# A change to a kernel

A Trainium2 kernel in raw Bass. Each change is traced through the code before it is run; then its result is given, and at the end why.

## The inputs

From the reference program:

~~~python
kernel_name = 'mk_flamingo_gated_d2_seqx_r8_8bfa4c'
~~~

The reference program's inputs, by name, type and shape:

~~~text
x: float32 [4, 256, 256]
ctx_512: float32 [4, 256, 64]
g_xattn: float32 [2]
g_ffn: float32 [2]
L0_xattn_W_k: float32 [64, 64]
L0_xattn_b_k: float32 [64]
L0_xattn_ln_gamma: float32 [256]
L0_xattn_ln_beta: float32 [256]
L0_ffn_gate_w: float32 [1024, 256]
L0_ffn_gate_b: float32 [1024]
L0_ffn_val_w: float32 [1024, 256]
L0_ffn_val_b: float32 [1024]
L0_ffn_out_w: float32 [256, 1024]
L0_ffn_out_b: float32 [256]
L1_xattn_Wq: float32 [2048, 256]
L1_xattn_w_kc_q: float32 [16, 128, 192]
L1_xattn_w_kc_kv: float32 [16, 128, 64]
L1_xattn_W_qr: float32 [16, 192, 64]
L1_xattn_W_kr: float32 [16, 64, 64]
L1_xattn_Wo: float32 [256, 2048]
L1_ffn_gating_w: float32 [256, 8]
L1_ffn_w1: float32 [8, 256, 1024]
L1_ffn_b1: float32 [8, 1024]
L1_ffn_w2: float32 [8, 1024, 256]
L1_ffn_b2: float32 [8, 256]
~~~

## The kernel

This version passes the check below. Parts that the changes do not touch are left out, as marked.

~~~python
from contextlib import ExitStack
import numpy as np
import concourse.bass as bass
from concourse import mybir
ALU = mybir.AluOpType
ACT = mybir.ActivationFunctionType
AX = mybir.AxisListType
F32 = mybir.dt.float32
F16 = mybir.dt.float16
BF16 = mybir.dt.bfloat16
U32 = mybir.dt.uint32
P = 128
B, S, D = 4, 256, 256
T = B * S
NT = T // P
TPB = S // P
# ... lines 17 to 20 left out
HALF = DCQ // 2
# ... lines 22 to 26 left out
NE, TOPK, EH = 8, 2, 1024
MH = EH // P
CAP = -(-T * TOPK * 5 // (NE * 4))
SLOTS = NE * CAP
W3 = CAP - 2 * P
# ... lines 32 to 35 left out
TURN = (0, 2, 1, 3)
SPLITS = (8, 12, 16, 32)
def program(nc, A, out):
    ctx = ExitStack()
    with ctx:
        def sb(name, shape, dt=F32):
            return ctx.enter_context(nc.sbuf_tensor(name, shape, dt))
        def sem(name):
            return ctx.enter_context(nc.semaphore(name))
# ... lines 45 to 62 left out
        x_sb = sb("x_sb", [P, NT, D])
        y_sb = sb("y_sb", [P, NT, D])
# ... lines 65 to 73 left out
        tgf = sb("tgf", [P, 2])
        tgx1 = sb("tgx1", [P, 1])
        stats = sb("stats", [P, NT, 6])
        mv = sb("mv", [P, NT, 2])
# ... lines 78 to 80 left out
        rstd = sb("rstd", [P, NT])
# ... lines 82 to 176 left out
        rows_tok = rows_u[:, :, D]
        rows_wt = rows_w.rearrange("p (t c) -> p t c", t=NT)[:, :, D + 1:D + 1 + NE]
# ... lines 179 to 185 left out
        bufT = w3([2, KC * CAP], F16)
        hs = [w3([MH, CAP], F16) for _ in range(2)]
        hr = w3([2, CAP])
# ... lines 189 to 191 left out
        sel = w4([NT, CAP], F16)
        iotac = w4([CAP], F16)
        b2c = zq[:, NG * 2 * 2 * P:NG * 2 * 2 * P + NE * P].rearrange("p (e c) -> p e c", e=NE)
        b1s = sb("b1s", [P, NE * MH])
        b1w = sb("b1w", [P, NE * MH])
        gwt = sb("gwt", [P, KC, NE])
        trib = sb("trib", [P, P], BF16)
        onesb = sb("onesb", [P, P], BF16)
# ... lines 200 to 205 stand in the diff
        v8 = sb("v8", [P, NT, 8])
        i8 = sb("i8", [P, NT, 8], U32)
        idf = sb("idf", [P, NT, TOPK])
        oh = sb("oh", [P, NT, TOPK, NE])
        ohs = sb("ohs", [P, NT, NE], BF16)
        pr = sb("pr", [P, NT, TOPK, NE])
        pos = sb("pos", [P, NT, TOPK])
        base = sb("base", [P, NT, TOPK])
        sl = sb("sl", [P, NT, TOPK])
        sl2 = sb("sl2", [P, NT, TOPK])
        scat = sb("scat", [P, NT * TOPK], U32)
        wsel = sb("wsel", [P, NT, TOPK, NE])
        tokid = sb("tokid", [P, NT], U32)
# ... lines 219 to 222 left out
        ws = sb("ws", [P, NT])
        wn = sb("wn", [P, NT, TOPK])
# ... lines 225 to 227 left out
        d_x, d_c, d_k, d_w, d_gb = [sem(f"d_x{i}") for i in range(2)], sem("d_c"), sem("d_k"), [sem(f"d_w{i}") for i in range(3)], sem("d_gb")
        d_g, d_l, d_i, d_r = sem("d_g"), sem("d_l"), sem("d_i"), sem("d_r")
        d_n, d_m, d_z, d_t = sem("d_n"), [sem(f"d_m{i}") for i in range(2)], sem("d_z"), sem("d_t")
        d_e, d_b, d_zero, d_scat, d_slot = sem("d_e"), sem("d_b"), sem("d_zero"), sem("d_scat"), [sem(f"d_slot{i}") for i in range(2)]
        d_add, d_out = [sem(f"d_add{i}") for i in range(6)], sem("d_out")
        c_dve, c_pool, c_act = sem("c_dve"), sem("c_pool"), sem("c_act")
        s_init = sem("s_init")
        v_st, g_rs = [sem(f"v_st{i}") for i in range(4)], [sem(f"g_rs{i}") for i in range(4)]
        v_u0, v_u1, v_u2, v_ob, g_xb = sem("v_u0"), sem("v_u1"), sem("v_u2"), sem("v_ob"), sem("g_xb")
        s_tanh = sem("s_tanh")
        p_kvT, a_kvT, p_kv, v_kv = sem("p_kvT"), sem("a_kvT"), sem("p_kv"), sem("v_kv")
        v_y0, p_yT0, a_yT0, p_oT, a_oT = sem("v_y0"), sem("p_yT0"), sem("a_yT0"), sem("p_oT"), sem("a_oT")
        p_sim, v_sst, g_srs, v_z, g_z, v_nm0, a_exp0 = (sem("p_sim"), sem("v_sst"), sem("g_srs"), sem("v_z"),
                                                       sem("g_z"), sem("v_nm0"), sem("a_exp0"))
        a_abs, p_abs, v_tern = sem("a_abs"), sem("p_abs"), sem("v_tern")
        v_q, p_qT, a_qT, p_gv, v_gv, a_silu = sem("v_q"), sem("p_qT"), sem("a_qT"), sem("p_gv"), sem("v_gv"), sem("a_silu")
        g_u, v_hq, p_hT, a_hT, p_fo = sem("g_u"), sem("v_hq"), sem("p_hT"), sem("a_hT"), sem("p_fo")
        v_qs2, a_rnd = sem("v_qs2"), sem("a_rnd")
        a_neg, p_set, a_hi, p_lo, a_lo, p_ks, a_ks = (sem("a_neg"), sem("p_set"), sem("a_hi"), sem("p_lo"), sem("a_lo"),
                                                     sem("p_ks"), sem("a_ks"))
        v_y2, p_yT2, a_yT2, v_yT2 = sem("v_y2"), sem("p_yT2"), sem("a_yT2"), sem("v_yT2")
        v_kr, p_kr, a_kr, v_krl = sem("v_kr"), sem("p_kr"), sem("a_kr"), sem("v_krl")
        p_qb, v_t1, v_t2, g_rope = sem("p_qb"), sem("v_t1"), sem("v_t2"), sem("g_rope")
        p_qz, a_qz, v_qz = sem("p_qz"), sem("a_qz"), sem("v_qz")
        p_sc, v_max, a_exp, p_at, a_at, v_at, p_cx = (sem("p_sc"), sem("v_max"), sem("a_exp"), sem("p_at"),
# ... lines 253 to 262 stand in the diff
        UD = 5 * FH // 8
        NCONST = 16 * 7
        SIM_BANK = (0, 1, 3, 4)
        KB = 3 * NG + NH // 2
        KS_BANK = (6, 7, 7, 6, 7, 6, 7, 7)
        Y2_BANK = (6, 7, 6, 7)
        SEL_BANK = ((1, 3), (4, 5))
        def unit(u):
# ... lines 271 to 286 left out
        def routed(n, at):
            return [n // NH - 1] if n >= NH and n % NH == at else []
        def tile_bank(c):
            return bank[(0, 1, 0)[c % QT]]
        def pair_of(b):
            return slice(TPB * b, TPB * b + TPB)
        block = ctx.enter_context(nc.Block())
        @block.sync
        def _(sp):
            for h in range(2):
                sp.dma_start(x_sb[:, 4 * h:4 * h + 4, :], x_v[:, 4 * h:4 * h + 4, :]).then_inc(d_x[h], 16)
# ... lines 298 to 313 left out
            for i in range(SLOTS // (2 * CAP)):
                sp.dma_start(buf_d[2 * CAP * i:2 * CAP * (i + 1), :], A["empty"]).then_inc(d_zero, 16)
# ... lines 316 to 331 left out
            def dispatched(e):
                if e == 0:
                    sp.wait_ge(d_scat, 16 * NT * TOPK)
                elif e >= 2:
                    sp.wait_ge(p_bT, 2 * (e - 1))
                    sp.wait_ge(v_meta, e - 1)
                sp.dma_start(slots_u[:, e % 2, 0:2, :], buf_d[e * CAP:e * CAP + 2 * P, :].rearrange("(a p) c -> p a c", p=P))\
                    .then_inc(d_slot[e % 2], 16)
                sp.dma_start(slots_u[0:W3, e % 2, 2, :], buf_d[e * CAP + 2 * P:(e + 1) * CAP, :]).then_inc(d_slot[e % 2], 16)
                sp.dma_start(slots_u[W3:2 * W3, e % 2, 2, D:D + 1 + NE], buf_d[e * CAP + 2 * P:(e + 1) * CAP, D:D + 1 + NE])\
# ... lines 342 to 344 left out
            for b in range(B):
                if b == B - 1:
                    sp.wait_ge(p_qz, NGB)
                    sp.dma_start(iotac, A["iotac"]).then_inc(d_sel, 16)
# ... lines 349 to 352 left out
                sp.dma_start(out_v[:, pair_of(b), :], x_sb[:, pair_of(b), :]).then_inc(d_out, 16)
# ... lines 354 to 360 left out
        @block.gpsimd
        def _(pool):
            chain = [0]
            def link(ins):
                chain[0] += 1
                ins.then_inc(c_pool, 1)
                pool.wait_ge(c_pool, chain[0])
            nc.gpsimd.memset(onesf[:, :], 1.0).then_inc(s_init, 1)
# ... lines 369 to 375 stand in the diff
            def std(k, b):
                pool.wait_ge(v_st[k], b + 1)
                inv_std(TPB * b, TPB * b + TPB, g_rs[k], mv, vareps, rstd, 1e-5)
            def scale_std(b):
                pool.wait_ge(v_sst, b + 1)
                inv_std(TPB * b, TPB * b + TPB, g_srs, mv2, ve2, rstd2, 1e-6)
            def scale_shift(b):
                pool.wait_ge(v_z, b + 1)
                if b == 0:
                    pool.wait_ge(d_l, 64)
                zz = y_sb[:, TPB * b:TPB * b + TPB, :]
                link(nc.gpsimd.tensor_tensor(zz, zz, gab.unsqueeze(1).broadcast_to([P, TPB, D]), ALU.mult))
                nc.gpsimd.tensor_tensor(zz, zz, beb.unsqueeze(1).broadcast_to([P, TPB, D]), ALU.add)\
                    .then_inc(g_z, 1)
            def add_out_bias(b):
                pool.wait_ge(v_ob, 1)
                pool.wait_ge(v_q, TPB * (b + 1))
                xs = x_sb[:, TPB * b:TPB * b + TPB, :]
                nc.gpsimd.tensor_tensor(xs, xs, ob_b.unsqueeze(1).broadcast_to([P, TPB, D]), ALU.add).then_inc(g_xb, 1)
# ... lines 395 to 419 left out
            pool.wait_ge(d_t, 32)
            def rotate(c):
                pool.wait_ge(v_t2, 2 * c + 2)
                pool.wait_ge(v_t1, c + 1)
                if c >= QT:
                    pool.wait_ge(p_qz, c // QT)
                nc.gpsimd.tensor_tensor(rope[:, c % QT, :], t1[:, c % 2, :], t2[:, c % 2, :], ALU.add)\
# ... lines 427 to 439 stand in the diff
                for i in range(TPB * TOPK * b, TPB * TOPK * (b + 1)):
                    nc.gpsimd.indirect_dma_start(
                        out=buf_d[:, :], out_offset=bass.IndirectOffsetOnAxis(ap=scat[:, i:i + 1], axis=0),
                        in_=rows_u[:, i // TOPK, :], in_offset=None).then_inc(d_scat, 16)
            pool.wait_ge(v_hq, NT)
            pool.wait_ge(p_hT, NT)
            for c in range(2):
                rotate(c)
            std(2, B - 1)
            for c in range(2, 2 * QT):
                rotate(c)
            for n in range(NHB):
                for c in tiles_at(n):
# ... lines 453 to 460 stand in the diff
            route_rows(B - 1)
            route_out(B - 1)
            def add_rows(e, i):
                k = 3 * e + i
                pool.wait_ge(v_oe, k + 1)
                if k == 0:
                    pool.wait_ge(d_out, 16 * B)
# ... lines 468 to 471 left out
                nc.gpsimd.indirect_dma_start(
                    out=rows_out, out_offset=bass.IndirectOffsetOnAxis(ap=tslot[:, e, i:i + 1], axis=0),
                    in_=oe[:, k % 6, 0:d], in_offset=None, compute_op=ALU.add).then_inc(d_add[k % 6], 16)
            for e in range(NE):
                for m in range(MH):
                    n = e * MH + m
                    pool.wait_ge(v_h, n + 1)
                    nc.gpsimd.tensor_tensor(hs[1][:, m, :], hr[:, n % 2, :], hs[0][:, m, :], ALU.subtract)\
# ... lines 480 to 486 left out
        def _(act):
            A_ = nc.scalar.activation
# ... lines 489 to 506 left out
            act.dma_start(spare[:, :], A["spare"]).then_inc(d_c, 16)
            act.dma_start(tokid[:, :], A["tokid"]).then_inc(d_c, 16)
            act.dma_start(side[:, :], A["side"]).then_inc(d_c, 16)
            act.wait_ge(s_init, 4)
            act.wait_ge(d_g, 32)
            A_(tgx[:, :], gx[:, :], ACT.Tanh).then_inc(s_tanh, 1)
            A_(tgf[:, :], gf[:, :], ACT.Tanh).then_inc(s_tanh, 1)
            act.wait_ge(d_l, 64)
            for i in range(2):
                act.wait_ge(p_kvT, i + 1)
                A_(kvT0[0:DC, 512 * i:512 * i + 512], bank[i][0:DC, :], ACT.Identity, bias=bkc[0:DC, :])\
                    .then_inc(a_kvT, 1)
            def rows_turned(b):
                act.wait_ge(p_yT0, b + 1)
                A_(yt_f[:, :, b * S:(b + 1) * S], bank[4 + b % 2].rearrange("p (a b) -> p a b", a=KC), ACT.Copy)\
                    .then_inc(a_yT0, 1)
            def out_turned(b):
# ... lines 524 to 526 left out
                A_(outT[0:DC, b % 2, :], bank[2][0:DC, 0:S], ACT.Copy, scale=1 / 16.0).then_inc(a_oT, 1)
            def weight_mean(i):
                act.wait_ge(d_w[i], 16)
                A_((gtern, vtern, otern)[i].rearrange("p a b -> p (a b)"), wraw[i], ACT.Abs, accum_out=wabs[:, i:i + 1])\
                    .then_inc(a_abs, 1)
            def sim_exp(b):
                act.wait_ge(v_nm0, b + 1)
                for t in (TPB * b, TPB * b + 1):
                    A_(y_sb[:, t, :], y_sb[:, t, :], ACT.Exp, bias=nm0[:, t:t + 1], accum_out=sum0[:, t:t + 1])\
                        .then_inc(a_exp0, 1)
            def unit_high(u):
                act.wait_ge(p_set, u + 1)
                src, dst = unit(u)
                A_(dst[0], src, ACT.Copy, scale=WS).then_inc(a_hi, 1)
            def unit_low(u):
                act.wait_ge(p_lo, u + 1)
                src, dst = unit(u)
                A_(dst[1], src, ACT.Copy, scale=WS).then_inc(a_lo, 1)
# ... lines 545 to 553 left out
            A_(kvr[0], kvdup[:, :, 0, :], ACT.Copy).then_inc(a_kr, 1)
            for i in range(2):
                act.wait_ge(p_kr, i + 1)
                A_(kvt[0][:, 512 * i:512 * i + 512], bank[2 - 2 * i][:, :], ACT.Copy).then_inc(a_kr, 1)
            act.wait_ge(d_r, 80)
            A_(neg16[:, :], ident16[:, :], ACT.Copy, scale=-1.0 / WS).then_inc(a_neg, 1)
# ... lines 560 to 566 left out
            def key_side(u):
                act.wait_ge(p_ks, u + 1)
                A_(zp[:, u, :], bank[KS_BANK[u]][:, 0:2 * P], ACT.Copy).then_inc(a_ks, 1)
            def q_turned(t):
# ... lines 571 to 573 left out
                A_(qT[:, t % 2, :], bank[0][:, 0:P].bitcast(BF16), ACT.Copy).then_inc(a_qT, 1)
            def yth_of(b):
                act.wait_ge(p_yT2, b + 1)
                A_(yth[:, :, b * S:(b + 1) * S], bank[Y2_BANK[b]].rearrange("p (a b) -> p a b", a=KC), ACT.Copy)\
                    .then_inc(a_yT2, 1)
            for s in range(NT + 2):
# ... lines 580 to 586 left out
                if s < NT:
                    act.wait_ge(v_gv, 2 * s + 1)
                    A_(g_sb[:, s % 2, :], g_sb[:, s % 2, :], ACT.Silu).then_inc(a_silu, 1)
                if s >= 2:
                    act.wait_ge(p_hT, s - 1)
                    A_(hqT[:, s % 2, :], bank[5][:, :].bitcast(BF16), ACT.Copy).then_inc(a_hT, 1)
# ... lines 593 to 598 left out
                if 1 <= s <= NT:
                    t = s - 1
                    act.wait_ge(v_qs2, t + 1)
                    A_(v_sb[:, t % 2, :], v_sb[:, t % 2, :], ACT.Identity, bias=magic[:, :], scale=qs2[:, t:t + 1])\
# ... lines 603 to 609 left out
            def qz_high(g):
# ... lines 611 to 613 left out
                A_(qz[0][:, g % 2, :].rearrange("p (a b) -> p a b", a=2), qz_ps, ACT.Copy).then_inc(a_qz, 1)
            def exps(n):
# ... lines 616 to 621 left out
                for st in range(TPB):
                    A_(e_sb[:, n % 2, st * S:(st + 1) * S], bank[3 + n % 2][:, st * S:(st + 1) * S], ACT.Exp,
                       bias=nmax[:, n % 2, st:st + 1], accum_out=esum[:, g % 2, st, TURN[h]:TURN[h] + 1]).then_inc(a_exp, 1)
            def at_high(n):
# ... lines 626 to 628 left out
                A_(at[0][:, n % 2, :], bank[5][:, :], ACT.Copy).then_inc(a_at, 1)
            def ct_high(g):
# ... lines 631 to 633 left out
                A_(ct[0], bank[2][:, :], ACT.Copy).then_inc(a_ct, 1)
            def split_high(k):
                e, q = k // 4, k % 4
                act.wait_ge(d_e, 32 * (e + 1))
                if e >= 2:
                    act.wait_ge(p_oe, 3 * (e - 1))
                A_(we[q // 2][0][:, e % 2, (q % 2) * EH:(q % 2 + 1) * EH],
                   eraw[:, q // 2, (q % 2) * EH:(q % 2 + 1) * EH], ACT.Copy, scale=WS).then_inc(a_we, 1)
            def route_turned(b):
                act.wait_ge(p_yT3, b + 1)
                if b >= 1:
# ... lines 645 to 652 stand in the diff
            for n in range(NHB):
                g, h = n // G, n % G
                for b in routed(n, 10):
                    route_exp(b)
                if n % 2 == 0:
                    exps(n + 1)
                at_high(n)
                if n % 2 == 1 and n + 1 < NHB:
                    exps(n + 1)
                if h == 1 and g + 1 < NGB:
                    qz_high(g + 1)
                if h == 2 and g >= 1:
# ... lines 665 to 670 stand in the diff
            route_turned(B - 1)
            route_exp(B - 1)
            def rows_high(e):
                act.wait_ge(p_bT, 2 * e + 1)
                if e >= 1:
                    act.wait_ge(p_h, MH * e)
                    A_(bufT[:, 0, :], bank[0][:, :].bitcast(F16)[:, 0:KC * CAP], ACT.Copy).then_inc(a_bT, 1)
                else:
                    for kc in range(KC):
                        ins = A_(bufT[:, 0, kc * CAP:(kc + 1) * CAP], bank[SEL_BANK[0][kc]][:, 0:CAP], ACT.Copy)
                    ins.then_inc(a_bT, 1)
            rows_high(0)
            for e in range(NE):
                for m in range(MH):
# ... lines 685 to 688 left out
                    A_(hs[0][:, m, :], bank[2 + n % 3][:, 0:CAP], ACT.Relu, bias=b1w[:, n:n + 1]).then_inc(a_h, 1)
# ... lines 690 to 697 left out
        def _(dve):
            V = nc.vector
            chain = [0]
            def link(ins):
                chain[0] += 1
                ins.then_inc(c_dve, 1)
                dve.wait_ge(c_dve, chain[0])
            def normed(t, sig):
                V.tensor_scalar(y_sb[:, t, :], x_sb[:, t, :], mv[:, t, 0:1], rstd[:, t:t + 1],
                                ALU.subtract, ALU.mult).then_inc(sig, 1)
            def stats_of(b, sig):
                for t in (TPB * b, TPB * b + 1):
                    ins = V.bn_stats(stats[:, t, :], x_sb[:, t, :])
                link(ins)
                for t in (TPB * b, TPB * b + 1):
                    ins = V.bn_aggr(mv[:, t, :], stats[:, t, :])
                ins.then_inc(sig, 1)
            def rows_normed(k, b, sig):
                dve.wait_ge(g_rs[k], b + 1)
                for t in (TPB * b, TPB * b + 1):
                    normed(t, sig)
            for h in range(2):
# ... lines 720 to 722 left out
                for b in (2 * h, 2 * h + 1):
                    rows_normed(0, b, v_y0)
            dve.wait_ge(p_kv, 1)
            dve.wait_ge(d_l, 64)
            V.tensor_tensor(kv0, bank[2][:, :].rearrange("p (a b) -> p a b", a=NT),
                            bkb.unsqueeze(1).broadcast_to([P, NT, DC]), ALU.add).then_inc(v_kv, 1)
            xr = ctx_n[:, :, :].rearrange("p (b i) d -> p b i d", b=B)
            def context_sines():
# ... lines 731 to 736 left out
                link(ins)
            def context_rotated():
                for b in range(B):
                    ins = V.tensor_tensor(xr[:, b], xr[:, b], kcos[:, :, :], ALU.mult)
                link(ins)
                link(V.tensor_tensor(ctx_n[:, :, :], ctx_n[:, :, :], yb.rearrange("p (t d) -> p t d", t=NT), ALU.add))
                for j in range(2):
                    V.tensor_copy(kvdup[:, :, j, :], ctx_n[:, :, :]).then_inc(v_kr, 1)
            def thresholds():
                dve.wait_ge(p_abs, 1)
                link(V.tensor_scalar(gw[:, :], bank[5][:, 0:3], 1.0 / (FH * D), 1e-5, ALU.mult, ALU.max))
                V.tensor_scalar(thr[:, :], gw[:, :], 0.5, None, ALU.mult)
                link(V.tensor_scalar(nthr[:, :], gw[:, :], -0.5, None, ALU.mult))
            def below(i):
                dst = (gtern, vtern, otern)[i].rearrange("p a b -> p (a b)")
                link(V.tensor_scalar(dst, wraw[i], nthr[:, i:i + 1], None, ALU.is_lt))
            def above(i):
                dst = (gtern, vtern, otern)[i].rearrange("p a b -> p (a b)")
                V.scalar_tensor_tensor(dst, wraw[i], thr[:, i:i + 1], dst, ALU.is_gt, ALU.subtract).then_inc(v_tern, 1)
            def sim_stats(b):
# ... lines 757 to 760 left out
                link(ins)
# ... lines 762 to 764 left out
            def sim_normed(b):
                dve.wait_ge(g_srs, b + 1)
                sm = bank[SIM_BANK[b]].rearrange("p (a b) -> p a b", a=TPB)
                for i in range(TPB):
                    t = TPB * b + i
                    ins = V.tensor_scalar(y_sb[:, t, :], sm[:, i, :], mv2[:, t, 0:1], rstd2[:, t:t + 1],
                                          ALU.subtract, ALU.mult)
                ins.then_inc(v_z, 1)
            def sim_max(b):
                dve.wait_ge(g_z, b + 1)
                ts = slice(TPB * b, TPB * b + TPB)
                V.tensor_reduce(nm0[:, ts], y_sb[:, ts, :], AX.X, ALU.max, negate=True).then_inc(v_nm0, 1)
            def sim_update(b):
# ... lines 778 to 781 left out
                link(V.reciprocal(r0[:, ts], sum0[:, ts]))
                link(V.tensor_scalar(r0[:, ts], r0[:, ts], tgx[:, 0:1], None, ALU.mult))
                for t in (TPB * b, TPB * b + 1):
                    V.scalar_tensor_tensor(x_sb[:, t, :], y_sb[:, t, :], r0[:, t:t + 1], x_sb[:, t, :],
                                           ALU.mult, ALU.add).then_inc(v_u0, 1)
# ... lines 787 to 789 left out
            def q_rows(b):
                ts = slice(TPB * b, TPB * b + TPB)
                dve.wait_ge(g_rs[1], b + 1)
                for t in (TPB * b, TPB * b + 1):
                    ins = V.tensor_scalar(y_sb[:, t, :], x_sb[:, t, :], mv[:, t, 0:1], rstd[:, t:t + 1],
                                          ALU.subtract, ALU.mult)
                link(ins)
                link(V.tensor_reduce(am[:, ts], y_sb[:, ts, :], AX.X, ALU.max, apply_absolute_value=True))
                link(V.tensor_scalar(am[:, ts], am[:, ts], 1e-5, 1 / 127.0, ALU.max, ALU.mult))
                link(V.reciprocal(qs[:, ts], am[:, ts]))
                V.tensor_scalar(sgs[:, ts], am[:, ts], gw[:, 0:1], None, ALU.mult)
                V.tensor_scalar(svs[:, ts], am[:, ts], gw[:, 1:2], None, ALU.mult)
                for t in (TPB * b, TPB * b + 1):
                    ins = V.tensor_scalar(y_sb[:, t, :], y_sb[:, t, :], qs[:, t:t + 1], MAGIC, ALU.mult, ALU.add)
                link(ins)
                for t in (TPB * b, TPB * b + 1):
                    V.tensor_scalar(q_sb[:, t, :], y_sb[:, t, :], MAGIC, 127.0, ALU.subtract, ALU.min).then_inc(v_q, 1)
            def keys_low():
                dve.wait_ge(a_kr, 1)
                V.tensor_tensor(kvr[1], kvdup[:, :, 0, :], kvr[0], ALU.subtract).then_inc(v_krl, 1)
                for i in range(2):
                    dve.wait_ge(a_kr, i + 2)
                    V.tensor_tensor(kvt[1][:, 512 * i:512 * i + 512], bank[2 - 2 * i][:, :],
                                    kvt[0][:, 512 * i:512 * i + 512], ALU.subtract).then_inc(v_krl, 1)
# ... lines 814 to 846 left out
            V.tensor_scalar(gwo[:, :], tgf[:, 0:1], gw[:, 2:3], None, ALU.mult)
            V.tensor_scalar(ob_b, ob_b, tgf[:, 0:1], None, ALU.mult).then_inc(v_ob, 1)
            def evict(s, dst, first, scale, bias):
                dve.wait_ge(p_gv, 2 * s + (2 if first == 3 else 1))
                for i in range(2):
                    ins = V.scalar_tensor_tensor(dst[:, s % 2, 512 * i:512 * i + 512], bank[first + i][:, :], scale[:, s:s + 1],
                                                 bias[:, 512 * i:512 * i + 512], ALU.mult, ALU.add)
                ins.then_inc(v_gv, 1)
            def h_rows(t):
# ... lines 856 to 858 left out
                V.tensor_scalar(hq[:, t % 2, :], v_sb[:, t % 2, :], MAGIC, 127.0, ALU.subtract, ALU.min).then_inc(v_hq, 1)
            def peak(t):
# ... lines 861 to 863 left out
                link(V.tensor_tensor(v_sb[:, r, 0:UD], v_sb[:, r, 0:UD], g_sb[:, r, 0:UD], ALU.mult))
                dve.wait_ge(g_u, t + 1)
                link(V.tensor_reduce(am2[:, t:t + 1], v_sb[:, r, :], AX.X, ALU.max, apply_absolute_value=True))
                link(V.tensor_scalar(am2[:, t:t + 1], am2[:, t:t + 1], 1e-5, 1 / 127.0, ALU.max, ALU.mult))
                V.reciprocal(qs2[:, t:t + 1], am2[:, t:t + 1]).then_inc(v_qs2, 1)
                V.tensor_scalar(sos[:, t:t + 1], am2[:, t:t + 1], gwo[:, 0:1], None, ALU.mult)
            def ffn_out(t):
                dve.wait_ge(p_fo, t + 1)
                dve.wait_ge(g_xb, t // TPB + 1)
                V.scalar_tensor_tensor(x_sb[:, t, :], bank[5][:, 0:D], sos[:, t:t + 1], x_sb[:, t, :], ALU.mult, ALU.add)\
                    .then_inc(v_u1, 1)
            def ytl_of(b):
                dve.wait_ge(a_yT2, b + 1)
                V.tensor_tensor(ytl[:, :, b * S:(b + 1) * S], bank[Y2_BANK[b]].rearrange("p (a b) -> p a b", a=KC),
                                yth[:, :, b * S:(b + 1) * S], ALU.subtract).then_inc(v_yT2, 1)
# ... lines 879 to 890 left out
            for s in range(NT + 2):
# ... lines 892 to 916 left out
                if s >= 4 and s % 2 == 0:
                    rows_normed(2, (s - 4) // 2, v_y2)
            dve.wait_ge(d_c, NCONST)
            V.tensor_scalar(tgx1[:, :], tgx[:, 1:2], 1.0 / WS, None, ALU.mult)
            def qz_low(g):
                dve.wait_ge(a_qz, g + 1)
                hi, lo = [q[:, g % 2, :].rearrange("p (a b) -> p a b", a=2) for q in qz]
                V.tensor_tensor(lo, qz_ps, hi, ALU.subtract).then_inc(v_qz, 1)
# ... lines 925 to 930 left out
            def at_low(n):
                dve.wait_ge(a_at, n + 1)
                V.tensor_tensor(at[1][:, n % 2, :], bank[5][:, :], at[0][:, n % 2, :], ALU.subtract).then_inc(v_at, 1)
# ... lines 934 to 937 left out
            def norm(g):
# ... lines 939 to 943 left out
                V.tensor_tensor(cxn.rearrange("p (a b) -> p a b", b=DC),
                                bank[6][:, :].rearrange("p (a b) -> p a b", b=DC),
                                rs.unsqueeze(2).broadcast_to([P, TPB * G, DC]), ALU.mult).then_inc(v_norm, 1)
            def ct_low(g):
                dve.wait_ge(a_ct, g + 1)
                V.tensor_tensor(ct[1], bank[2][:, :], ct[0], ALU.subtract).then_inc(v_ct, 1)
            def update(b):
                dve.wait_ge(p_out, NG * (b + 1))
                ts = slice(TPB * b, TPB * b + TPB)
                V.scalar_tensor_tensor(x_sb[:, ts, :], bank[7][:, :].rearrange("p (a b) -> p a b", a=TPB), tgx1[:, 0:1],
                                       x_sb[:, ts, :], ALU.mult, ALU.add).then_inc(v_u2, 1)
            def split_low(k):
# ... lines 956 to 958 left out
                V.scalar_tensor_tensor(we[q // 2][1][:, e % 2, part], eraw[:, q // 2, part], WS,
                                       we[q // 2][0][:, e % 2, part], ALU.mult, ALU.subtract).then_inc(v_we, 1)
            def route_stats(b):
                dve.wait_ge(v_u2, b + 1)
                stats_of(b, v_st[3])
            def both(a, b):
                return a[:, pair_of(b)].rearrange("p t k e -> p (t k) e")
            def route_best(b):
# ... lines 967 to 988 stand in the diff
                link(V.tensor_reduce(es[:, ts], el[:, ts, :], AX.X, ALU.add))
                link(V.reciprocal(es[:, ts], es[:, ts]))
                link(V.tensor_tensor(gates[:, ts, :], el[:, ts, 0:TOPK], es[:, ts].unsqueeze(2).broadcast_to([P, TPB, TOPK]),
                                     ALU.mult))
                link(V.tensor_tensor(ws[:, ts], gates[:, ts, 0], gates[:, ts, 1], ALU.add))
                link(V.tensor_scalar(ws[:, ts], ws[:, ts], 1e-8, None, ALU.add))
                V.reciprocal(ws[:, ts], ws[:, ts]).then_inc(v_ws, 1)
            def route_meta(b):
                ts = pair_of(b)
                dve.wait_ge(v_ws, b + 1)
                link(V.tensor_scalar(ws[:, ts], ws[:, ts], tgf[:, 1:2], None, ALU.mult))
                link(V.tensor_tensor(wn[:, ts, :], gates[:, ts, :], ws[:, ts].unsqueeze(2).broadcast_to([P, TPB, TOPK]),
                                     ALU.mult))
# ... lines 1002 to 1012 stand in the diff
                    .then_inc(v_cnt, 1)
            def route_place(b):
# ... lines 1015 to 1026 stand in the diff
                    dve.wait_ge(d_sel, 16)
                    dve.wait_ge(g_rope, QT * NGB)
                for t in (TPB * b, TPB * b + 1):
                    V.tensor_scalar(sel[:, t, :], iotac, pos0[:, t:t + 1], None, ALU.is_equal).then_inc(v_sel, 1)
            turn(2)
            rows_normed(2, B - 1, v_y2)
            ytl_of(2)
            turn(3)
# ... lines 1035 to 1040 left out
            for n in range(NHB):
# ... lines 1042 to 1052 left out
                    turn(c)
                if h == 1 and g + 1 < NGB:
                    qz_low(g + 1)
                if h == 2 and g >= 1:
                    ct_low(g - 1)
                if h == 3 and g >= 1 and g % NG == 0:
                    update(g // NG - 1)
                if n in SPLITS:
# ... lines 1061 to 1079 stand in the diff
            select(1)
            ct_low(NGB - 1)
            select(2)
# ... lines 1083 to 1091 stand in the diff
            dve.wait_ge(d_b, 48)
            def rows_low(e):
                dve.wait_ge(p_bT, 2 * e + 2)
                if e >= 1:
                    dve.wait_ge(p_h, MH * e)
                    V.tensor_copy(bufT[:, 1, :], bank[1][:, :].bitcast(F16)[:, 0:KC * CAP]).then_inc(v_bT, 1)
                else:
                    for kc in range(KC):
                        ins = V.tensor_copy(bufT[:, 1, kc * CAP:(kc + 1) * CAP], bank[SEL_BANK[1][kc]][:, 0:CAP])
                    ins.then_inc(v_bT, 1)
            def slot_meta(e):
                dve.wait_ge(d_slot[e % 2], 48 * (e // 2 + 1))
                V.tensor_copy(wslot[:, e, :], slots_wt[:, e % 2, :, e])
                link(V.tensor_copy(thalf[:, e:e + 1], slots_tok[:, e % 2, 2:3]))
                link(V.tensor_scalar(thalf[:, e:e + 1], thalf[:, e:e + 1], 2.0, side[:, 0:1], ALU.mult, ALU.add))
                V.tensor_copy(tslot[:, e, 2:3], thalf[:, e:e + 1])
                V.tensor_copy(tslot[:, e, 0:2], slots_tok[:, e % 2, 0:2]).then_inc(v_meta, 1)
            rows_low(0)
            route_weights(B - 1)
            route_meta(B - 1)
            for e in range(NE):
                for m in range(MH):
# ... lines 1114 to 1117 left out
                    V.tensor_scalar(hr[:, n % 2, :], bank[2 + n % 3][:, 0:CAP], b1w[:, n:n + 1], 0.0, ALU.add, ALU.max)\
# ... lines 1119 to 1127 left out
                for i in range(3):
# ... lines 1129 to 1132 left out
                    d, bias = (D, b2b) if i < 2 else (P, b2c)
# ... lines 1134 to 1136 left out
                    link(V.scalar_tensor_tensor(oe[:, k % 6, 0:d], bank[5 + i][:, 0:d], 1.0 / (WS * WS), bias[:, e, :],
                                                ALU.mult, ALU.add))
# ... lines 1139 to 1141 left out
        def _(pe):
# ... lines 1143 to 1153 left out
            def turn_rows0(b):
# ... lines 1155 to 1157 left out
                for it in range(TPB):
                    for jc in range(KC):
                        ins = TR(bank[4 + b % 2][:, jc * S + it * P:jc * S + (it + 1) * P],
                                 y_sb[:, TPB * b + it, jc * P:(jc + 1) * P], identf[:, :])
# ... lines 1162 to 1234 left out
            pe.wait_ge(s_init, 4)
# ... lines 1236 to 1294 left out
            def turn_y2(b):
                pe.wait_ge(v_y2, TPB * (b + 1))
                pe.wait_ge(a_ks, (1, 3, 6, 8)[b])
                for it in range(TPB):
                    for kc in range(KC):
                        ins = TR(bank[Y2_BANK[b]][:, kc * S + it * P:kc * S + (it + 1) * P],
                                 y_sb[:, TPB * b + it, kc * P:(kc + 1) * P], identf[:, :])
# ... lines 1302 to 1433 left out
            def project(g):
# ... lines 1435 to 1437 left out
                    pe.wait_ge(v_u2, b)
                for pair in range(2):
                    for a, w in PASSES:
                        for st in range(TPB):
                            first = g % NG == 0 and pair == 0 and (a, w) == (0, 0)
                            last = g % NG == NG - 1 and pair == 1 and (a, w) == PASSES[-1]
                            ins = M(bank[7][:, st * S:(st + 1) * S], ct[a][:, pair * S + st * P:pair * S + (st + 1) * P],
                                    nn[w][:, 2 * (g % NG) + pair, :], start=(first and st == 0), stop=last,
# ... lines 1446 to 1452 stand in the diff
                        ins = TR(bank[0][:, kc * S + it * P:kc * S + (it + 1) * P],
                                 y_sb[:, TPB * b + it, kc * P:(kc + 1) * P], identf[:, :])
                ins.then_inc(p_yT3, 1)
            def route_logits(b):
                pe.wait_ge(a_yT3, b + 1)
                pe.wait_ge(v_t1, min(QT * (NG * (b + 1) + 4), QT * NGB))
                for t in range(TPB):
                    for kc in range(KC):
                        ins = M(bank[0][:, t * NE:(t + 1) * NE], yt4[:, kc, t * P:(t + 1) * P], gwt[:, kc, :],
# ... lines 1462 to 1468 stand in the diff
                M(bank[0][:, 0:TPB * NE], trib[:, :], oh2[:, t0 * NE:(t0 + TPB) * NE], start=True, stop=False,
                  skip_group_check=True)
                for j in range(t0):
                    M(bank[0][:, 0:TPB * NE], onesb[:, :], oh2[:, j * NE:(j + TPB) * NE], start=False, stop=False,
                      skip_group_check=True)
                M(bank[0][:, NE:2 * NE], onesb[:, :], oh2[:, 0:NE], start=False, stop=True,
                  skip_group_check=True).then_inc(p_pos, 1)
# ... lines 1476 to 1483 left out
            for n in range(NHB):
# ... lines 1485 to 1490 left out
                for b in routed(n, 6):
                    pe.wait_ge(a_yT3, b + 1)
                for b in routed(n, 10):
                    pe.wait_ge(v_best, TPB * (b + 1))
                for b in routed(n, 14):
                    pe.wait_ge(v_cnt, 2 * b + 2)
# ... lines 1497 to 1504 left out
                for b in routed(n, 5):
                    route_turn(b)
                for b in routed(n, 8):
                    route_logits(b)
                for b in routed(n, 12):
                    route_count(b)
            def select_rows(b):
                for t in (TPB * b, TPB * b + 1):
                    pe.wait_ge(v_sel, t + 1)
                    pe.wait_ge(g_row, t + 1)
                    for part in range(2):
                        for kc in range(KC):
                            ins = M(bank[SEL_BANK[part][kc]][:, 0:CAP], rows[:, t, part * D + kc * P:part * D + (kc + 1) * P],
# ... lines 1518 to 1528 left out
            route_count(B - 1)
            select_rows(B - 1)
            def turn_rows(e):
# ... lines 1532 to 1534 left out
                for part in range(2):
                    o = bank[part][:, :].bitcast(F16)
                    for kc in range(KC):
                        for i in range(3):
                            w = min(P, CAP - P * i)
                            ins = TR(o[:, kc * CAP + i * P:kc * CAP + i * P + w],
                                     slots[0:w, e % 2, i, part * D + kc * P:part * D + (kc + 1) * P], ident16[0:w, 0:w])
                    ins.then_inc(p_bT, 1)
            for e in range(NE):
                pe.wait_ge(a_bT, e + 1)
                pe.wait_ge(v_we, 4 * (e + 1))
                for m in range(MH):
# ... lines 1547 to 1550 left out
                    for a, w in PASSES:
                        if m == 0 and a == 1:
                            pe.wait_ge(v_bT, e + 1)
                        for kc in range(KC):
                            ins = M(bank[2 + n % 3][:, 0:CAP], we[0][w][:, e % 2, kc * EH + m * P:kc * EH + (m + 1) * P],
                                    bufT[:, a, kc * CAP:(kc + 1) * CAP], start=(k == 0), stop=(k == 5))
# ... lines 1557 to 1573 left out
                for m in range(MH):
                    for k, (a, w) in enumerate(PASSES):
                        for j in range(2):
                            ins = M(bank[7][j * W3:(j + 1) * W3, 0:P], hs[a][:, m, 2 * P:CAP],
# ... lines 1578 to 1580 left out
def tables():
# ... lines 1582 to 1589 left out
    both = [np.stack([t[:, at].T, t[:, at + HALF].T], axis=1) for t in (cos, sin)]
    cosq, sinq = [(b.reshape(QT, P, 2 * S).transpose(1, 0, 2) / np.float32(WS)).astype(np.float32) for b in both]
# ... lines 1592 to 1595 left out
    empty = np.zeros((2 * CAP, RW // 2), np.uint32)
    empty[:, D] = T + np.arange(2 * CAP) % CAP
    return {
        "cosq": cosq, "sinq": sinq, "kcos": kcos, "ksin": ksin, "identf": eye, "ident16": eye.astype(np.float16),
        "identb": eye.astype(mybir.dt.np(BF16)), "trib": np.triu(np.ones((P, P), np.float32), 1).astype(mybir.dt.np(BF16)),
        "spare": SLOTS + np.arange(P, dtype=np.float32).reshape(P, 1), "side": (np.arange(P) // W3).astype(np.float32).reshape(P, 1),
        "tokid": np.arange(T, dtype=np.uint32).reshape(NT, P).T, "empty": empty,
        "iota8": np.tile(np.arange(NE, dtype=np.float32), (P, 1)),
        "iotac": np.tile(np.arange(1, CAP + 1, dtype=np.float16), (P, 1)),
    }
def kernel(**inputs):
# ... lines 1607 to 1640 left out
    out = nc.dram_tensor("out_x", (T + CAP, D), F32, kind="ExternalOutput").ap()
# ... lines 1642 to 1644 left out
~~~

## The check

Each version is built for the chip and then run in the instruction-level simulator with its race detector on. The run must end, and the outputs must be finite and agree with the reference within bounds. A version can fail by a data race, a semaphore race, a deadlock, NaN or inf, wrong values, a read of memory that it has not written, or a refusal by the build. The simulator fills memory that was never written with NaN and refuses most reads of bytes that still belong to an earlier tile.

## Change 1, to the kernel above

~~~diff
--- before.py
+++ after.py
@@ -200,6 +200,10 @@
         iota8 = sb("iota8", [P, NE])
         spare = sb("spare", [P, 1])
         pos0 = sb("pos0", [P, NT])
+        nb3 = sb("nb3", [P, NT])
+        half4 = sb("half4", [P, TPB, 4])
+        quart2 = sb("quart2", [P, TPB, 2])
+        minus = sb("minus", [P, NT])
         el = sb("el", [P, NT, NE])
         es = sb("es", [P, NT])
         gates = sb("gates", [P, NT, TOPK])
@@ -253,10 +257,10 @@
                                                      sem("a_at"), sem("v_at"), sem("p_cx"))
         v_rsum = sem("v_rsum")
         v_norm, p_ct, a_ct, v_ct, p_out = sem("v_norm"), sem("p_ct"), sem("a_ct"), sem("v_ct"), sem("p_out")
-        v_y3, g_row, p_yT3, a_yT3, p_lg = sem("v_y3"), sem("g_row"), sem("p_yT3"), sem("a_yT3"), sem("p_lg")
-        v_top, v_best, v_cnt, v_ws, v_rows = sem("v_top"), sem("v_best"), sem("v_cnt"), sem("v_ws"), sem("v_rows")
-        v_sel, d_sel, v_base = sem("v_sel"), sem("d_sel"), sem("v_base")
-        v_el, a_el, v_oh, p_pos, v_idx, v_meta = sem("v_el"), sem("a_el"), sem("v_oh"), sem("p_pos"), sem("v_idx"), sem("v_meta")
+        s_y3, g_row, p_yT3, a_yT3, p_lg = sem("s_y3"), sem("g_row"), sem("p_yT3"), sem("a_yT3"), sem("p_lg")
+        g_nb, v_top, v_best, v_cnt, v_ws, s_rows = sem("g_nb"), sem("v_top"), sem("v_best"), sem("v_cnt"), sem("v_ws"), sem("s_rows")
+        v_sel, d_sel, s_base = sem("v_sel"), sem("d_sel"), sem("s_base")
+        s_el, a_el, s_oh, p_pos, s_idx, v_meta = sem("s_el"), sem("a_el"), sem("s_oh"), sem("p_pos"), sem("s_idx"), sem("v_meta")
         a_we, v_we = sem("a_we"), sem("v_we")
         p_bT, a_bT, v_bT = sem("p_bT"), sem("a_bT"), sem("v_bT")
         p_h, a_h, v_h, g_h, p_oe, v_oe = sem("p_h"), sem("a_h"), sem("v_h"), sem("g_h"), sem("p_oe"), sem("v_oe")
@@ -369,7 +373,8 @@
             nc.gpsimd.memset(onesb[:, :], 1.0).then_inc(s_init, 1)
             nc.gpsimd.memset(mhalf[:, :], -0.5).then_inc(s_init, 1)
             nc.gpsimd.memset(magic[:, :], MAGIC).then_inc(s_init, 1)
-            pool.wait_ge(s_init, 4)
+            nc.gpsimd.memset(minus[:, :], -1.0).then_inc(s_init, 1)
+            pool.wait_ge(s_init, 5)
             def inv_std(a, b, stat, src, ve, dst, eps):
                 link(nc.gpsimd.tensor_scalar(ve[:, a:b], src[:, a:b, 1], eps, None, ALU.add))
                 nc.gpsimd.tensor_tensor(dst[:, a:b], ve[:, a:b], mhalf[:, a:b], ALU.pow).then_inc(stat, 1)
@@ -427,13 +432,46 @@
                     .then_inc(g_rope, 1)
             def route_rows(b):
                 for t in (TPB * b, TPB * b + 1):
-                    pool.wait_ge(v_y3, t + 1)
+                    pool.wait_ge(s_y3, t + 1)
                     link(nc.gpsimd.tensor_copy(rows[:, t, 0:D], y_sb[:, t, :]))
                     nc.gpsimd.tensor_tensor(rows[:, t, D:2 * D], y_sb[:, t, :], rows[:, t, 0:D], ALU.subtract)\
                         .then_inc(g_row, 1)
+            def route_bias(b):
+                ts = pair_of(b)
+                pool.wait_ge(g_rs[3], b + 1)
+                link(nc.gpsimd.tensor_tensor(nb3[:, ts], mv[:, ts, 0], rstd[:, ts], ALU.mult))
+                nc.gpsimd.tensor_scalar(nb3[:, ts], nb3[:, ts], -1.0, None, ALU.mult).then_inc(g_nb, 1)
+            def both(a, b):
+                return a[:, pair_of(b)].rearrange("p t k e -> p (t k) e")
+            def route_sides(b):
+                ts = pair_of(b)
+                pool.wait_ge(s_oh, b + 1)
+                nc.gpsimd.tensor_tensor(el[:, ts, :], v8[:, ts, :], v8[:, ts, 0].unsqueeze(2).broadcast_to([P, TPB, NE]),
+                                        ALU.subtract).then_inc(s_el, 1)
+                nc.gpsimd.tensor_scalar(base[:, ts, :], idf[:, ts, :], float(CAP), spare[:, 0:1], ALU.mult, ALU.subtract)\
+                    .then_inc(s_base, 1)
+            def route_weights(b):
+                ts = pair_of(b)
+                pool.wait_ge(a_el, b + 1)
+                link(nc.gpsimd.tensor_tensor(half4[:, :, :], el[:, ts, 0:4], el[:, ts, 4:8], ALU.add))
+                link(nc.gpsimd.tensor_tensor(quart2[:, :, :], half4[:, :, 0:2], half4[:, :, 2:4], ALU.add))
+                link(nc.gpsimd.tensor_tensor(es[:, ts], quart2[:, :, 0], quart2[:, :, 1], ALU.add))
+                link(nc.gpsimd.tensor_tensor(es[:, ts], es[:, ts], minus[:, ts], ALU.pow))
+                link(nc.gpsimd.tensor_tensor(gates[:, ts, :], el[:, ts, 0:TOPK], es[:, ts].unsqueeze(2)
+                                             .broadcast_to([P, TPB, TOPK]), ALU.mult))
+                link(nc.gpsimd.tensor_tensor(ws[:, ts], gates[:, ts, 0], gates[:, ts, 1], ALU.add))
+                link(nc.gpsimd.tensor_scalar(ws[:, ts], ws[:, ts], 1e-8, None, ALU.add))
+                link(nc.gpsimd.tensor_tensor(ws[:, ts], ws[:, ts], minus[:, ts], ALU.pow))
+                link(nc.gpsimd.tensor_tensor(wn[:, ts, :], gates[:, ts, :], ws[:, ts].unsqueeze(2)
+                                             .broadcast_to([P, TPB, TOPK]), ALU.mult))
+                link(nc.gpsimd.tensor_scalar(wn[:, ts, :], wn[:, ts, :], tgf[:, 1:2], None, ALU.mult))
+                link(nc.gpsimd.tensor_tensor(both(wsel, b), both(oh, b), wn[:, ts, :].rearrange("p t k -> p (t k)").unsqueeze(2)
+                                             .broadcast_to([P, TPB * TOPK, NE]), ALU.mult))
+                link(nc.gpsimd.tensor_copy(rows_tok[:, ts], tokid[:, ts]))
+                nc.gpsimd.tensor_tensor(rows_wt[:, ts, :], wsel[:, ts, 0, :], wsel[:, ts, 1, :], ALU.add).then_inc(s_rows, 1)
             def route_out(b):
-                pool.wait_ge(v_idx, b + 1)
-                pool.wait_ge(v_rows, b + 1)
+                pool.wait_ge(s_idx, b + 1)
+                pool.wait_ge(s_rows, b + 1)
                 pool.wait_ge(g_row, TPB * (b + 1))
                 if b == 0:
                     pool.wait_ge(d_zero, 16 * (SLOTS // (2 * CAP)))
@@ -453,8 +491,13 @@
                     rotate(c)
                 for b in routed(n, 3):
                     std(3, b)
+                    route_bias(b)
                 for b in routed(n, 4):
                     route_rows(b)
+                for b in routed(n, 9):
+                    route_sides(b)
+                for b in routed(n, 11):
+                    route_weights(b)
                 for b in routed(n, 15):
                     route_out(b)
             std(3, B - 1)
@@ -645,8 +688,12 @@
                     act.wait_ge(p_lg, b)
                 A_(yt4, bank[0][:, :].rearrange("p (a b) -> p a b", a=KC), ACT.Copy).then_inc(a_yT3, 1)
             def route_exp(b):
-                act.wait_ge(v_el, b + 1)
+                act.wait_ge(s_el, b + 1)
                 A_(el[:, pair_of(b), :], el[:, pair_of(b), :], ACT.Exp).then_inc(a_el, 1)
+            def route_normed(b):
+                act.wait_ge(g_nb, b + 1)
+                for t in (TPB * b, TPB * b + 1):
+                    A_(y_sb[:, t, :], x_sb[:, t, :], ACT.Identity, bias=nb3[:, t:t + 1], scale=rstd[:, t:t + 1]).then_inc(s_y3, 1)
             qz_high(0)
             yth_of(B - 1)
             exps(0)
@@ -665,6 +712,8 @@
                     ct_high(g - 1)
                 if n in SPLITS:
                     split_high(SPLITS.index(n))
+                for b in routed(n, 4):
+                    route_normed(b)
                 for b in routed(n, 5):
                     route_turned(b)
             ct_high(NGB - 1)
@@ -967,22 +1016,26 @@
                 dve.wait_ge(p_lg, b + 1)
                 for i in range(TPB):
                     V.max(v8[:, TPB * b + i, :], bank[0][:, i * NE:(i + 1) * NE]).then_inc(v_top, 1)
-            def route_choice(b):
-                ts = pair_of(b)
+            def route_index(b):
                 dve.wait_ge(v_top, TPB * (b + 1))
                 for i in range(TPB):
                     t = TPB * b + i
                     ins = V.max_index(i8[:, t, :], v8[:, t, :], bank[0][:, i * NE:(i + 1) * NE]).then_inc(v_best, 1)
+            def route_choice(b):
+                ts = pair_of(b)
                 dve.wait_ge(v_best, TPB * (b + 1))
                 link(V.tensor_copy(idf[:, ts, :], i8[:, ts, 0:TOPK]))
                 link(V.tensor_tensor(both(oh, b), iota8[:, :].unsqueeze(1).broadcast_to([P, TPB * TOPK, NE]),
                                      idf[:, ts, :].rearrange("p t k -> p (t k)").unsqueeze(2)
                                      .broadcast_to([P, TPB * TOPK, NE]), ALU.is_equal))
-                V.tensor_tensor(ohs[:, ts, :], oh[:, ts, 0, :], oh[:, ts, 1, :], ALU.add).then_inc(v_oh, 1)
+                V.tensor_tensor(ohs[:, ts, :], oh[:, ts, 0, :], oh[:, ts, 1, :], ALU.add).then_inc(s_oh, 1)
+            def route_sides(b):
+                ts = pair_of(b)
+                dve.wait_ge(s_oh, b + 1)
                 V.tensor_tensor(el[:, ts, :], v8[:, ts, :], v8[:, ts, 0].unsqueeze(2).broadcast_to([P, TPB, NE]),
-                                ALU.subtract).then_inc(v_el, 1)
+                                ALU.subtract).then_inc(s_el, 1)
                 V.tensor_scalar(base[:, ts, :], idf[:, ts, :], float(CAP), spare[:, 0:1], ALU.mult, ALU.subtract)\
-                    .then_inc(v_base, 1)
+                    .then_inc(s_base, 1)
             def route_weights(b):
                 ts = pair_of(b)
                 dve.wait_ge(a_el, b + 1)
@@ -1002,11 +1055,11 @@
                 link(V.tensor_tensor(both(wsel, b), both(oh, b), wn[:, ts, :].rearrange("p t k -> p (t k)").unsqueeze(2)
                                      .broadcast_to([P, TPB * TOPK, NE]), ALU.mult))
                 V.tensor_copy(rows_tok[:, ts], tokid[:, ts])
-                V.tensor_tensor(rows_wt[:, ts, :], wsel[:, ts, 0, :], wsel[:, ts, 1, :], ALU.add).then_inc(v_rows, 1)
+                V.tensor_tensor(rows_wt[:, ts, :], wsel[:, ts, 0, :], wsel[:, ts, 1, :], ALU.add).then_inc(s_rows, 1)
             def route_count(b):
                 ts = pair_of(b)
                 dve.wait_ge(p_pos, b + 1)
-                dve.wait_ge(v_oh, b + 1)
+                dve.wait_ge(s_oh, b + 1)
                 cnt = bank[0][:, 0:TPB * NE].rearrange("p (a b) -> p a b", a=TPB)
                 V.scalar_tensor_tensor(pos0[:, ts], cnt[:, :, 0], 1.0, ohs[:, ts, 0], ALU.add, ALU.mult).then_inc(v_cnt, 1)
                 V.tensor_tensor(pr[:, ts, :, :], cnt.unsqueeze(2).broadcast_to([P, TPB, TOPK, NE]), oh[:, ts, :, :], ALU.mult)\
@@ -1015,12 +1068,12 @@
                 ts = pair_of(b)
                 js = slice(TPB * TOPK * b, TPB * TOPK * (b + 1))
                 dve.wait_ge(v_cnt, 2 * b + 2)
-                dve.wait_ge(v_base, b + 1)
+                dve.wait_ge(s_base, b + 1)
                 link(V.tensor_reduce(pos[:, ts, :], pr[:, ts, :, :], AX.X, ALU.add))
                 link(V.tensor_tensor(sl[:, ts, :], pos[:, ts, :], base[:, ts, :], ALU.add))
                 link(V.scalar_tensor_tensor(sl2[:, ts, :], pos[:, ts, :], float(CAP), sl[:, ts, :], ALU.is_lt, ALU.mult))
                 V.tensor_scalar(scat[:, js], sl2[:, ts, :].rearrange("p a b -> p (a b)"), spare[:, 0:1], None, ALU.add)\
-                    .then_inc(v_idx, 1)
+                    .then_inc(s_idx, 1)
             def select(b):
                 dve.wait_ge(v_cnt, 2 * b + 2)
                 if b == 0:
@@ -1061,19 +1114,16 @@
                     split_low(SPLITS.index(n))
                 for b in routed(n, 3):
                     route_stats(b)
-                for b in routed(n, 4):
-                    rows_normed(3, b, v_y3)
                 for b in routed(n, 8):
                     route_best(b)
+                for b in routed(n, 8):
+                    route_index(b)
                 for b in routed(n, 9):
                     route_choice(b)
                 for b in routed(n, 12):
-                    route_weights(b)
+                    route_count(b)
                 for b in routed(n, 13):
-                    route_count(b)
                     route_place(b)
-                for b in routed(n, 14):
-                    route_meta(b)
             norm_sums(NGB - 1)
             select(0)
             norm(NGB - 1)
@@ -1083,9 +1133,11 @@
             V.tensor_scalar(b1w[:, :], b1s[:, :], WS, None, ALU.mult)
             update(B - 1)
             route_stats(B - 1)
-            rows_normed(3, B - 1, v_y3)
+            rows_normed(3, B - 1, s_y3)
             route_best(B - 1)
+            route_index(B - 1)
             route_choice(B - 1)
+            route_sides(B - 1)
             route_count(B - 1)
             select(B - 1)
             route_place(B - 1)
@@ -1446,7 +1498,7 @@
                                     skip_group_check=True)
                 ins.then_inc(p_out, 1)
             def route_turn(b):
-                pe.wait_ge(v_y3, TPB * (b + 1))
+                pe.wait_ge(s_y3, TPB * (b + 1))
                 pe.wait_ge(v_t1, min(QT * (NG * (b + 1) + 3), QT * NGB))
                 for it in range(TPB):
                     for kc in range(KC):
@@ -1462,7 +1514,7 @@
                                 start=(kc == 0), stop=(kc == KC - 1))
                 ins.then_inc(p_lg, 1)
             def route_count(b):
-                pe.wait_ge(v_oh, b + 1)
+                pe.wait_ge(s_oh, b + 1)
                 pe.wait_ge(v_t1, min(QT * (NG * (b + 1) + 5), QT * NGB))
                 oh2 = ohs[:, :, :].rearrange("p a b -> p (a b)")
                 t0 = TPB * b
~~~

### Trace

**1. The diff, hunk by hunk.**
- Buffers: `nb3`, `half4`, `quart2`, `minus` are added, roughly 112 bytes per partition.
- Semaphores: `v_y3, v_rows, v_base, v_el, v_oh, v_idx` become `s_…`; `g_nb` is new; `v_ws` stays.
- Pool start: a fifth memset (`minus`); the pool's own wait goes to 5.
- Pool helpers: `route_bias`, `route_sides` and `route_weights` are new; `route_out` takes renamed waits.
- Pool loop: bias at 3, sides at 9, weights at 11.
- ACT: `route_exp` is renamed; `route_normed` is called at 4.
- DVE helpers: `route_index` and `route_sides` are split out of `route_choice`; the rest is renames.
- DVE loop: normed at 4, weights at 12 and meta at 14 leave; index goes to 8, count to 12, place to 13.
- DVE tail: index and sides are added for `B - 1`.
- PE: `s_y3` and `s_oh` waits.

**2. s_init.** ACT and PE still wait for 4 while five increments exist. Can 4 be met without `magic`? All five memsets sit on the Pool queue, and the Trainium skill's GPSIMD page has each core finish its share of instruction N before N+1, with completion needing all eight cores. The fifth therefore cannot count before the fourth. `minus` is read only by the pool, after its wait for 5.

**3. Normalisation moved to ACT, batch 0.** Only `routed` values 0, 1, 2 come from the loop; 3 is handled in the tail. At n = NH+3 the DVE increments `v_st[3]`. Pool `std(3, 0)` then raises `g_rs[3]` to 1, and `route_bias` waits for 1, multiplies `mv` by `rstd` under `link`, negates, and increments `g_nb`. ACT at NH+4 waits `g_nb` ≥ 1, so `nb3`, `rstd` and (through `v_st[3]` and `v_u2`) `x_sb` are ready. Are older readers of `y_sb` finished? PE `turn_y2` reads it, and ACT's `yth_of` waited `p_yT2`, with `yth_of(B - 1)` placed before the loop. The value x·rstd − mean·rstd is the same expression. Pool `route_rows` and PE `route_turn` wait on `s_y3`.

**4. Shared semaphore s_y3.** ACT makes increments 1 to 6, DVE 7 and 8. Can DVE's land early? DVE reaches `rows_normed(3, B - 1, s_y3)` after `route_best(2)`, which waits `p_lg` ≥ 3. That follows `route_turn(2)` with `s_y3` ≥ 6. The order holds.

**5. Sides on the pool.** `pool.wait_ge(s_oh, b + 1)` follows DVE's `route_choice`, itself after `v_best`, so `v8` and `idf` are complete. Who covers `spare` and `tokid`? DVE ran `dve.wait_ge(d_c, NCONST)` before its loop, and `s_oh` comes later, so the order is transitive. `tgf` was read by DVE earlier for `gwo`; its wait on the tanh lies in lines left out. `s_base`: `route_place(2)` on DVE waits for 3 before DVE makes increment 4. `s_el`: the pool issues the `el` instruction ahead of the `base` one, so the per-core order of step 2 puts its increment before `s_base` = 3 and hence before DVE's.

**6. Loop waits between engines.** Pool at NH+9 performs its `tiles_at` rotations, then waits for DVE NH+9's `s_oh`. ACT at NH+10 waits `s_el` from pool NH+9. Pool NH+11 waits `a_el` from ACT NH+10. DVE NH+13 waits `s_base` from pool NH+9. Pool NH+15 waits `s_idx` from DVE NH+13. Every edge points to an earlier or equal position. DVE's count, now at 12, waits `p_pos` from PE's iteration 12, which needs `v_t1` ≥ QT·(NG·(b+1)+5). At 8 the pair `route_best` and `route_logits` has the same form with +4, four heads earlier. `tiles_at` is left out, so exact tiles cannot be listed; no cycle is visible.

**7. Bank 0.** `max`, then `max_index`, both at 8, follow `p_lg`; PE waits `v_best` at 10. `route_count` at 12 precedes PE's `v_cnt` wait at 14. Reading earlier does not weaken either wait.

**8. Pool weights, batches 0 to 2.** `half4`, `quart2`, `es`, `gates`, `ws`, `wn` and `wsel` are chained by `link`. All operands are SBUF, so the rule that GPSIMD cannot touch PSUM is kept. `pow` with two tensors is already the form in `inv_std`. `half4` and `quart2` are reused by the next batch on the same engine after linked waits. The last instruction increments `s_rows`, and nothing here increments `v_ws`.

**9. Waits belonging to the removed DVE blocks.** The DVE loop lost `route_weights(b)` at 12 and `route_meta(b)` at 14. Which counters did they feed? DVE `route_weights` ends with `V.reciprocal(ws[:, ts], ws[:, ts]).then_inc(v_ws, 1)`. `route_meta` opens with `dve.wait_ge(v_ws, b + 1)`. Neither line lies in a hunk: one hunk ends at line 988, the next begins at 1002.

Before the change, DVE's `route_weights` ran for b = 0, 1, 2 and in the tail for 3, giving `v_ws` = 4. Now the only call is the tail's `route_weights(B - 1)`, giving `v_ws` = 1. The tail then calls `route_meta(B - 1)`, with b = 3: `dve.wait_ge(v_ws, 4)`. Does another engine add the missing three? The pool's `route_weights` increments `c_pool` and finally `s_rows`; ACT increments `a_el`. No printed line outside DVE's `route_weights` touches `v_ws`, and the diff adds none.

**10. Following the stall.** DVE passes `rows_low(0)`, then `route_weights(3)` once `a_el` is 4, then stops at `v_ws` ≥ 4 with 1. `s_rows` remains at 3, so pool `route_out(3)` waits for 4 without end. `d_scat` never reaches 16·NT·TOPK, SP's `dispatched(0)` never loads, and the expert phase does not complete. This holds on every schedule.

**11. Remaining shared counter.** `s_rows`: DVE's increment would come after `rows_low(0)`, which waits `p_bT`. That presumably follows `select_rows(3)` and so `g_row` = 8 from the pool, after its weights for batch 2; the first `p_bT` increment is in lines left out. This point is never reached in any case.

**12. Weighing.** The races considered close on printed waits, apart from a few left-out lines. The certain fault is the unmet DVE wait: one increment of `v_ws` against a demand of four. The forecast is a hang in the tail, at `route_meta(B - 1)`.

Verdict before the run: it deadlocks (chance of passing: 3 in 100).

### Result

The version deadlocked.

~~~text
DeadlockException: Deadlock detected!
simulate(): machine quiescent with 56 timeline(s) still parked — deadlock:
  core 0 I-1778: parked on SemWait { wait: SyncWait { sync_type: semaphore, id: 240, ant_name: Some("p_h"), wait_mode: sem_ge_imm, wait_value: Some(4), wait_reg: None }, receive_overhead_ns: 8 }
  core 0 I-3382: parked on SemWait { wait: SyncWait { sync_type: semaphore, id: 224, ant_name: Some("v_ws"), wait_mode: sem_ge_imm, wait_value: Some(4), wait_reg: None }, receive_overhead_ns: 7 }
[cut]
~~~

## Trying a fix

Step 9 found this fault. The cut message shows I-3382 parked on `v_ws` for 4, the `dve.wait_ge(v_ws, b + 1)` of `route_meta(B - 1)`, against one increment. The other printed line, I-1778, wants 4 of `p_h`, so the expert phase is stuck as well. The wait needs count 1.

~~~diff
--- before.py
+++ after.py
@@ -1049,5 +1049,5 @@
             def route_meta(b):
                 ts = pair_of(b)
-                dve.wait_ge(v_ws, b + 1)
+                dve.wait_ge(v_ws, 1)
                 link(V.tensor_scalar(ws[:, ts], ws[:, ts], tgf[:, 1:2], None, ALU.mult))
                 link(V.tensor_tensor(wn[:, ts, :], gates[:, ts, :], ws[:, ts].unsqueeze(2).broadcast_to([P, TPB, TOPK]),
~~~

The only remaining call of `route_meta` follows the only DVE call of `route_weights`, whose reciprocal raises `v_ws` to 1, so the wait still covers the write of `ws`. DVE then makes the fourth `s_rows` increment and `route_out(B - 1)` can run. What the hang hid is the risk: the order of that increment after the third, which likely holds through `p_bT`. Chance of passing: 87 in 100.

The patched version passed the check.

The run confirms that with `dve.wait_ge(v_ws, 1)` the version ends with right values and no reported race, in the simulator, since the patched version was not run on a chip. The patch cures the fault: the wait still follows the only reciprocal that raises `v_ws`. It gives up nothing of the change. The forecast guessed at left-out lines for `p_bT`, but printed lines give that order. The pool's `route_out(2)` waits for 3 of `s_rows` before `std(3, B - 1)`, and DVE's `rows_normed(3, B - 1, s_y3)` waits for `g_rs[3]` to reach 4, which only that `std` brings, before DVE reaches its own `s_rows` increment.

## Why change 1 failed

A wait for a count is met only if the increments that still run add up to at least that count, which follows from the code's `wait_ge` and `then_inc`. Before the change, four calls of DVE's `route_weights` made four increments, each ahead of the wait that needed it.

A chip would hang too: the Trainium skill's page on debugging hangs lists an unsatisfiable set of semaphore waits as a cause. Chip: not run.

The trace in hindsight. Steps 9 and 10 decided it, and they hold.

One sentence in step 9 is literally false: "No printed line outside DVE's `route_weights` touches `v_ws`". The declaration and `route_meta`'s wait also name it; none outside increments it, which is what the count needs. Step 1's "place to 13" is also wrong, harmlessly: `route_place` was at 13 before the change and stays there, and `route_count` is the one that moved, from 13 to 12. Step 6 drops the `min(..., QT * NGB)` around the `v_t1` demand, which can only lower that demand. Step 3 calls x·rstd − mean·rstd "the same expression": it is equal in algebra to (x − mean)·rstd, but its fp32 rounding can differ, and the patched run shows only that the results stay within the check's bounds.

Step 6 rested on left-out `tiles_at`, step 5 on an unseen tanh wait, and step 11 on a "presumably" about `p_bT`. The failing run settles step 6 in part: the parked wait stands in the tail, so DVE had come through its whole loop without a cycle. The place of the parked wait alone does not settle the tanh wait of step 5. The order that step 11 presumes follows from the printed waits on `s_rows` in `route_out(2)` and on `g_rs[3]` in `rows_normed`. The patched version has the same lines and ends without a reported cycle or race, in the simulator only.

To carry over. When some calls of a helper move to another engine or are removed while others stay, recount every semaphore the old helper incremented. Compare that count with index-based waits such as `b + 1`, including waits in lines the diff does not touch.
